# Rescheduling the split between FFN and attention: query rotations, FFN chunk 1 banks, norm steps and weight-chunk joins

A Trainium2 kernel in raw Bass, reviewed for correctness before it was run.

## The reference

~~~python
import numpy as np
import jax
import jax.numpy as jnp
def _softmax(x, axis=-1):
    return jax.nn.softmax(x, axis=axis)
def _gelu(x):
    return jax.nn.gelu(x, approximate=True)
def _silu(x):
    return jax.nn.silu(x)
def _sigmoid(x):
    return jax.nn.sigmoid(x)
def _layernorm(x, axis=-1, eps=1e-05):
    m = jnp.mean(x, axis=axis, keepdims=True)
    v = jnp.var(x, axis=axis, keepdims=True)
    return (x - m) / jnp.sqrt(v + eps)
def _scatter_add(tgt, idx, src, axis=0):
    return tgt.at[idx].add(src)
def _segment_sum(src, seg, n):
    return jax.ops.segment_sum(src, seg, n)
kernel_name = 'mk_seq_preln_d1_jaxref_r4_938cf9'
def setup_inputs(seed: int=0):
    np.random.seed(seed)
    _w = jnp.asarray
    def _L0_attn_setup():
        import jax, jax.numpy as jnp
        import numpy as np
        B, S, H = (2, 512, 512)
        NH = 16
        Q_LORA, KV_LORA = (384, 128)
        D_NOPE, D_ROPE, D_V = (128, 64, 128)
        D_QK = D_NOPE + D_ROPE
        SCALE = 1.0 / np.sqrt(D_QK)
        EPS = 1e-06
        def _freqs(seq_len):
            inv = 1.0 / 10000.0 ** (np.arange(0, D_ROPE, 2, dtype=np.float32) / D_ROPE)
            t = np.arange(seq_len, dtype=np.float32)
            f = np.outer(t, inv)
            return (jnp.asarray(np.cos(f)), jnp.asarray(np.sin(f)))
        def _rope_interleaved(x, cos, sin):
            b, s, h, d = x.shape
            xr = x.reshape(b, s, h, d // 2, 2)
            e, o = (xr[..., 0], xr[..., 1])
            c = cos[None, :, None, :]
            sn = sin[None, :, None, :]
            re = e * c - o * sn
            im = e * sn + o * c
            return jnp.stack([re, im], axis=-1).reshape(b, s, h, d)
        def _rmsnorm(x, w):
            xf = x.astype(jnp.float32)
            rms = jnp.sqrt(jnp.mean(xf * xf, axis=-1, keepdims=True) + EPS)
            return (w * (xf / rms)).astype(x.dtype)
        key = jax.random.key(seed)
        ks = jax.random.split(key, 6)
        def w(k, shape, fan_in):
            return jax.random.normal(k, shape, dtype=jnp.float32) * (1.0 / np.sqrt(fan_in))
        return {'hidden_states': jax.random.normal(ks[0], (B, S, H), dtype=jnp.float32), 'wq_a': w(ks[1], (Q_LORA, H), H), 'q_norm_w': jnp.ones((Q_LORA,), dtype=jnp.float32), 'wq_b': w(ks[2], (NH * D_QK, Q_LORA), Q_LORA), 'wkv_a': w(ks[3], (KV_LORA + D_ROPE, H), H), 'kv_norm_w': jnp.ones((KV_LORA,), dtype=jnp.float32), 'wkv_b': w(ks[4], (NH * (D_NOPE + D_V), KV_LORA), KV_LORA), 'wo': w(ks[5], (H, NH * D_V), NH * D_V)}
    _L0_attn_in = _L0_attn_setup()
    def _L0_ffn_setup():
        import jax, jax.numpy as jnp
        import numpy as np
        B, S, H, I = (1, 64, 512, 1536)
        def _quantized_matmul(x, w, scale):
            wq = w.astype(jnp.float8_e4m3fn).astype(x.dtype)
            y = jnp.einsum('bsi,io->bso', x, wq)
            return y * scale
        key = jax.random.key(seed)
        ks = jax.random.split(key, 7)
        return {'x': jax.random.normal(ks[0], (B, S, H), dtype=jnp.float32), 'gate_w': jax.random.normal(ks[1], (H, I), dtype=jnp.float32) * 0.02, 'up_w': jax.random.normal(ks[2], (H, I), dtype=jnp.float32) * 0.02, 'down_w': jax.random.normal(ks[3], (I, H), dtype=jnp.float32) * 0.02, 'gate_scale': jax.random.uniform(ks[4], (I,), dtype=jnp.float32, minval=0.5, maxval=1.5), 'up_scale': jax.random.uniform(ks[5], (I,), dtype=jnp.float32, minval=0.5, maxval=1.5), 'down_scale': jax.random.uniform(ks[6], (H,), dtype=jnp.float32, minval=0.5, maxval=1.5)}
    _L0_ffn_in = _L0_ffn_setup()
    _d = {'L0_attn_hidden_states': _L0_attn_in['hidden_states'], 'L0_attn_wq_a': _L0_attn_in['wq_a'], 'L0_attn_q_norm_w': _L0_attn_in['q_norm_w'], 'L0_attn_wq_b': _L0_attn_in['wq_b'], 'L0_attn_wkv_a': _L0_attn_in['wkv_a'], 'L0_attn_kv_norm_w': _L0_attn_in['kv_norm_w'], 'L0_attn_wkv_b': _L0_attn_in['wkv_b'], 'L0_attn_wo': _L0_attn_in['wo'], 'L0_ffn_gate_w': _L0_ffn_in['gate_w'], 'L0_ffn_up_w': _L0_ffn_in['up_w'], 'L0_ffn_down_w': _L0_ffn_in['down_w'], 'L0_ffn_gate_scale': _L0_ffn_in['gate_scale'], 'L0_ffn_up_scale': _L0_ffn_in['up_scale'], 'L0_ffn_down_scale': _L0_ffn_in['down_scale']}
    _x0 = _d['L0_attn_hidden_states']
    _d['L0_attn_hidden_states'] = jax.random.normal(jax.random.fold_in(jax.random.key(seed), 1), (8, 512, 512), dtype=_x0.dtype)
    del _x0
    return _d
def reference(L0_attn_hidden_states, L0_attn_wq_a, L0_attn_q_norm_w, L0_attn_wq_b, L0_attn_wkv_a, L0_attn_kv_norm_w, L0_attn_wkv_b, L0_attn_wo, L0_ffn_gate_w, L0_ffn_up_w, L0_ffn_down_w, L0_ffn_gate_scale, L0_ffn_up_scale, L0_ffn_down_scale):
    def _L0_attn_ref(hidden_states, wq_a, q_norm_w, wq_b, wkv_a, kv_norm_w, wkv_b, wo):
        import jax, jax.numpy as jnp
        import numpy as np
        B, S, H = (2, 512, 512)
        NH = 16
        Q_LORA, KV_LORA = (384, 128)
        D_NOPE, D_ROPE, D_V = (128, 64, 128)
        D_QK = D_NOPE + D_ROPE
        SCALE = 1.0 / np.sqrt(D_QK)
        EPS = 1e-06
        def _freqs(seq_len):
            inv = 1.0 / 10000.0 ** (np.arange(0, D_ROPE, 2, dtype=np.float32) / D_ROPE)
            t = np.arange(seq_len, dtype=np.float32)
            f = np.outer(t, inv)
            return (jnp.asarray(np.cos(f)), jnp.asarray(np.sin(f)))
        def _rope_interleaved(x, cos, sin):
            b, s, h, d = x.shape
            xr = x.reshape(b, s, h, d // 2, 2)
            e, o = (xr[..., 0], xr[..., 1])
            c = cos[None, :, None, :]
            sn = sin[None, :, None, :]
            re = e * c - o * sn
            im = e * sn + o * c
            return jnp.stack([re, im], axis=-1).reshape(b, s, h, d)
        def _rmsnorm(x, w):
            xf = x.astype(jnp.float32)
            rms = jnp.sqrt(jnp.mean(xf * xf, axis=-1, keepdims=True) + EPS)
            return (w * (xf / rms)).astype(x.dtype)
        b, s, _ = hidden_states.shape
        cos, sin = _freqs(s)
        q = hidden_states @ wq_a.T
        q = _rmsnorm(q, q_norm_w)
        q = (q @ wq_b.T).reshape(b, s, NH, D_QK)
        q_nope, q_pe = (q[..., :D_NOPE], q[..., D_NOPE:])
        kv = hidden_states @ wkv_a.T
        kv_c, k_pe = (kv[..., :KV_LORA], kv[..., KV_LORA:])
        kv_c = _rmsnorm(kv_c, kv_norm_w)
        k_pe = _rope_interleaved(k_pe[:, :, None, :], cos, sin)
        kv_x = (kv_c @ wkv_b.T).reshape(b, s, NH, D_NOPE + D_V)
        k_nope, v = (kv_x[..., :D_NOPE], kv_x[..., D_NOPE:])
        q_pe = _rope_interleaved(q_pe, cos, sin)
        qf = jnp.concatenate([q_nope, q_pe], axis=-1)
        kf = jnp.concatenate([k_nope, jnp.broadcast_to(k_pe, (b, s, NH, D_ROPE))], axis=-1)
        scores = jnp.einsum('bqhd,bkhd->bhqk', qf, kf) * SCALE
        attn = jax.nn.softmax(scores.astype(jnp.float32), axis=-1).astype(qf.dtype)
        out = jnp.einsum('bhqk,bkhd->bqhd', attn, v).reshape(b, s, NH * D_V)
        return out @ wo.T
    def _L0_ffn_ref(x, gate_w, up_w, down_w, gate_scale, up_scale, down_scale):
        import jax, jax.numpy as jnp
        import numpy as np
        B, S, H, I = (1, 64, 512, 1536)
        def _quantized_matmul(x, w, scale):
            wq = w.astype(jnp.float8_e4m3fn).astype(x.dtype)
            y = jnp.einsum('bsi,io->bso', x, wq)
            return y * scale
        gate = jax.nn.silu(_quantized_matmul(x, gate_w, gate_scale))
        up = _quantized_matmul(x, up_w, up_scale)
        fuse = gate * up
        return _quantized_matmul(fuse, down_w, down_scale)
    x = L0_attn_hidden_states
    x = x + _L0_attn_ref(_layernorm(x, axis=-1), L0_attn_wq_a, L0_attn_q_norm_w, L0_attn_wq_b, L0_attn_wkv_a, L0_attn_kv_norm_w, L0_attn_wkv_b, L0_attn_wo)
    x = x + _L0_ffn_ref(_layernorm(x, axis=-1), L0_ffn_gate_w, L0_ffn_up_w, L0_ffn_down_w, L0_ffn_gate_scale, L0_ffn_up_scale, L0_ffn_down_scale)
    return x
_drawn_inputs = setup_inputs
def setup_inputs(seed=0):
    import zlib
    import numpy as np
    out = dict(_drawn_inputs(seed))
    spreads = {'L0_attn_q_norm_w': (1.0, 0.6), 'L0_attn_kv_norm_w': (1.0, 0.2)}
    factors = {}
    for name, (base, spread) in spreads.items():
        noise = np.random.default_rng([zlib.crc32(name.encode()), seed]).standard_normal(out[name].shape)
        drawn = base * np.exp(spread * noise) if base else spread * noise
        out[name] = jnp.asarray(drawn.astype(out[name].dtype))
    for name, factor in factors.items():
        out[name] = (out[name] * factor).astype(out[name].dtype)
    return out
~~~

## The kernel before

This version passed the check below.

Parts that the change does not touch are left out, as marked.

~~~python
from contextlib import ExitStack
import concourse.bass as bass
import numpy as np
from concourse import mybir
F32 = mybir.dt.float32
F16 = mybir.dt.float16
F8 = mybir.dt.float8e4
I32 = mybir.dt.int32
U16 = mybir.dt.uint16
ALU = mybir.AluOpType
ACT = mybir.ActivationFunctionType
AX_X = mybir.AxisListType.X
P = 128
B, S, H = 8, 512, 512
NH = 16
QL, KL = 384, 128
DN, DR, DV = 128, 64, 128
DQK = DN + DR
FF = 1536
NT = S // P
NK = H // P
NQ = QL // P
NF = FF // P
HR = DR // 2
EPS_LN = 1e-5
EPS_RMS = 1e-6
XS = 2.0**6
WS = 2.0**8
QS = 2.0**6
KS = 2.0**6
SQ = 2.0**6
VS = 2.0**8
CS = 2.0**-7
FS = 2.0**4
PBOOST = 2.0**4
EXP_SCALE = float(1.0 / np.sqrt(DQK) / (SQ * KS))
LN_BOOST = float(np.log(PBOOST))
PROJ = 1.0 / (XS * WS)
QDOWN = SQ / (QS * WS)
NA = QL + KL + DR
FC = FF // 2
NC_FF = 3 * NK * FF // FC
def rounded_in(c):
    return 2 + c * (NH - 2) // NC_FF
def chunks_of(i):
    return [c for c in range(NC_FF) if rounded_in(c) == i]
LATENTS = [("q", 0), ("q", 1), ("k", 0), ("k", 1), ("q", 2), ("k", 2), ("q", 3), ("k", 3)]
N_CT = NH + 1
CHUNK_QT, CHUNK_KT, CHUNK_ROT = 2, 4, 5
N_ROT = 2 * NT
RSQRT_MAGIC = 0x5F3759DF
RSQRT_OPS = 12
def build(nc, x, w_a, w_pe, w_nope, w_k, w_v, w_o, norm_cols, kv_norm_row, w_ffn,
          gate_scale, up_scale, down_scale, ident_d, cos_d, sin_d, out):
    ctx = ExitStack()
    with ctx:
        def sb(name, shape, dt):
            return ctx.enter_context(nc.sbuf_tensor(name, shape, dt))
        def sem(name):
            return ctx.enter_context(nc.semaphore(name))
        WA = sb("WA", [P, 2, NK, QL + KL + DR], F16)
        WAB = sb("WAB", [P, 2, NH, QL], F16)
        WPE = sb("WPE", [P, 2, NQ, NH * DR], F16)
        WVO = sb("WVO", [P, 2, NH, H], F16)
        WFF = sb("WFF", [P, 3 * NK * FF], F16)
        WG = WFF[:, 0:NK * FF].rearrange("p (k f) -> p k f", k=NK)
        WU = WFF[:, NK * FF:2 * NK * FF].rearrange("p (k f) -> p k f", k=NK)
        WD = WFF[:, 2 * NK * FF:3 * NK * FF].rearrange("p (k f) -> p k f", k=NF)
# ... lines 69 to 87 left out
        ARENA_B = 109056
# ... lines 89 to 108 left out
        PH = carve(o_pbuf + 8192, F16, 2, NT, S)
        PL = carve(o_pbuf + 16384, F16, 2, NT, S)
        XN2 = carve(o_pbuf, F32, NT, H)
        TH = carve(o_pbuf, F32, 2, S)
        GT = carve(o_pbuf + 4096, F32, 2, S)
        YT = carve(o_pbuf, F32, NT, H)
        FT = carve(o_pbuf + 8192, F32, 2, S)
        FU = carve(o_pbuf + 12288, F16, 4, 2, S)
        DSC = carve(o_pbuf + 20480, F32, H)
        o_misc = take(6656)
        CT = carve(o_misc + 4608, F16, 2, S)
        o_q = take(8192)
        QA = carve(o_q, F16, 2, 2, S)
        Q1 = carve(o_q + 4096, F16, 2, S)
        KRAW = carve(o_q, F32, NT, KL + DR)
        KN, KPE = KRAW[:, :, 0:KL], KRAW[:, :, KL:KL + DR]
        KR = carve(o_q + 3072, F32, NT, DR)
        KTR = carve(o_q + 4096, F32, 4, NT * HR)
        KPN = carve(o_q + 6144, F16, NT, 2 * DR)
        KPL = carve(o_q + 7168, F16, NT, 2 * DR)
        KT = carve(take(2048), F16, 2, S)
        KV = carve(take(2048), F16, 2, NT, KL)
        KA = carve(take(1024), F16, S)
        KB = carve(take(1024), F16, S)
        QT = carve(take(6144), F16, 2, NQ, S)
        o_qpe = take(16384)
        QPE = carve(o_qpe, F16, NH, NT, 2 * DR)
        QN = carve(o_qpe + 9728, F32, NT, QL)
        JUNK = QPE.rearrange("p h t d -> p (h t d)")[:, 0:QL]
        o_xt, o_xr, o_xn = take(8192), take(8192), take(8192)
        o_pt = take(16384)
        PT = carve(o_pt, F16, 2, 2, NT, NT, P)
        TRG = carve(o_pt + 8192, F32, 2, 2, S)
        ROT_FFN = carve(o_pt, F32, 2, S)
        ROT_HEADS = carve(o_xt, F32, 2, S)
        XT = carve(o_xt, F16, 2, NK, S)
        XR = carve(o_xr, F32, NT, H)
        XN = carve(o_xn, F32, NT, H)
        XT1 = carve(o_xn, F16, 2, NT, NK, P)
        STG = carve(o_xt, F16, 2, NT, H)
        STG_FIRST = WFF[:, 3 * NK * FF - 2 * NT * H:].rearrange("p (a t h) -> p a t h", a=2, t=NT)
# ... lines 150 to 164 left out
        bank = [ctx.enter_context(nc.psum_tensor(f"bank{i}", [P, 512], F32)) for i in range(4, 8)]
        SC = ctx.enter_context(nc.psum_tensor("scores", [P, 4, 512], F32))
        BQ, BC, BO, BT = bank
        OBANK = (BO, BT, BC, BO)
        RBANK = (BO[:, :], BT[:, :])
        SETUP_KBANK = (BQ, BT, BC, BO)
        KBANK = (SC[:, 0], SC[:, 1], BQ, BT)
        QBANK = (BQ, BQ, SC[:, 2], SC[:, 3])
# ... lines 173 to 192 left out
        class Chain:
            def __init__(self, eng, name, base):
                self.eng, self.sem, self.base, self.n = eng, s[name], base, 0
            def add(self, ins):
                self.n += 1
                ins.then_inc(self.sem, 1)
            def wait(self):
                self.eng.wait_ge(self.sem, self.base + self.n)
            def link(self, ins):
                self.add(ins)
                self.wait()
        def tile(t):
            return slice(t * P, (t + 1) * P)
        def mul3(pe, dst, ls, rs, first, last):
            pe.matmul(dst, lhsT=ls(0), rhs=rs(0), start=first, stop=False)
            pe.matmul(dst, lhsT=ls(0), rhs=rs(1), start=False, stop=False)
            return pe.matmul(dst, lhsT=ls(1), rhs=rs(0), start=False, stop=last)
        def latent_banks(setup):
            q = [SC[:, t] for t in range(NT)] if setup else list(QBANK)
            return {"q": q, "k": list(SETUP_KBANK) if setup else list(KBANK)}
        def latents_order(setup):
            return [(w, t) for t in range(NT) for w in "qk"] if setup else LATENTS
        def rot_buf(n, setup):
            return (ROT_FFN if setup or n < N_ROT - 2 else ROT_HEADS)[:, n % 2]
        block = ctx.enter_context(nc.Block())
        N_A, N_PE, N_AB, N_VO = NK, NQ, NH // 4 * NQ, NH
        SETUP_N = N_A + N_PE + N_AB + N_VO
        def ab_step(m):
            hq, j = m // NQ, m % NQ
            src = SC[:, 1 + m % 3, :].rearrange("p (h n) -> p h n", h=4)
            return hq, j, src, lambda p: WAB[:, p, 4 * hq:4 * hq + 4, tile(j)], ncol[:, j:j + 1]
        def vo_step(h):
            return (BC, BO)[h % 2][:, :], lambda p: WVO[:, p, h, :], ncol[:, NQ:NQ + 1]
        @block.sync
        def _(sp):
# ... lines 228 to 233 left out
            sp.dma_start(sinT[:], sin_d.rearrange("(t p) d -> p t d", p=P)).then_inc(s["ld_const"], 16)
            sp.dma_start(gsc[:], gate_scale).then_inc(s["ld_const"], 16)
            sp.dma_start(usc[:], up_scale).then_inc(s["ld_const"], 16)
            sp.dma_start(g_kn, kv_norm_row.broadcast_to((P, KL))).then_inc(s["ld_k"], 16)
            sp.dma_start(g_k, w_k).then_inc(s["ld_k"], 16)
# ... lines 239 to 248 left out
            sp.wait_ge(s["w_psum"], N_AB + N_VO)
            sp.dma_start(XR, x[0].rearrange("(t p) d -> p t d", p=P)).then_inc(s["ld_res"], 16)
            xb = x.rearrange("b (t p) d -> b p t d", p=P)
            ob = out.rearrange("b (t p) d -> b p t d", p=P)
# ... lines 253 to 265 left out
            def prob_rows_lo(g, par, half):
# ... lines 267 to 269 left out
                sp.dma_start_transpose(PT[:, par, 1, two].rearrange("p t k q -> p (t k) q"),
                                       PL[:, par, two, :].rearrange("p t k -> p (t k)")).then_inc(p_t[par][half], 16)
            def head(i, base, par, ahead=True):
                g = base + i
                if ahead:
# ... lines 275 to 304 left out
            def batch(b, last, first=False):
# ... lines 306 to 308 left out
                for i in range(NH):
# ... lines 310 to 312 left out
                    if i == 0 and not first:
                        sp.wait_ge(s["stored"], b * (16 * NT))
                        sp.dma_start(XR, xb[bass.ds(b, 1)].rearrange("a p t d -> (a p) t d")).then_inc(s["ld_res"], 16)
                    if i == 1 - sooner and not last:
                        next_input(b)
# ... lines 318 to 342 left out
        def _(pe):
            def absorbed_weights(m):
# ... lines 345 to 347 left out
                if m < 3:
                    pe.wait_ge(s["xtl"], m + 2)
                else:
                    pe.wait_ge(s["w_lo"], N_A + N_PE + m - 2)
# ... lines 352 to 367 left out
            def x_transposes(u, t, src):
# ... lines 369 to 371 left out
                m.then_inc(s["xtp"], 1)
            def latent(which, t, setup=False):
                xt = (lambda p, k: XT[:, p, k, tile(t)]) if setup else (lambda p, k: XT1[:, p, t, k, :])
                c0, c1 = (0, QL) if which == "q" else (QL, NA)
# ... lines 376 to 379 left out
            def setup_latents(t):
                pe.wait_ge(s["xth"], t + 1)
                pe.wait_ge(s["xtl"], t + 1)
                latent("q", t, True)
                latent("k", t, True)
# ... lines 385 to 407 left out
            def setup_keys_and_rotated():
                key_transposes(0)
                for n in range(N_ROT):
# ... lines 411 to 415 left out
                    if n == NT - 1:
                        absorb(0, 0)
            def rotated_ahead(a, n):
                if n == 0:
                    pe.wait_ge(s["ktl"], a + 1)
# ... lines 421 to 507 left out
            def attention(b, last, first):
                base = b * NH
                if first:
                    absorb(1, 1)
                    pe.wait_ge(s["ka"], 1)
                    pe.wait_ge(s["kb"], 1)
                    pe.wait_ge(s["w_lo"], SETUP_N)
                else:
                    rotated_ahead(b, N_ROT - 2)
                scores(b, 0, 0)
                absorb(2, base + 2)
                if not first:
                    rotated_ahead(b, N_ROT - 1)
                head_step(b, 0, 1)
                with pe.Fori(1, NH // 2 - 1) as pair:
                    head_step(b, pair, 0)
                    head_step(b, pair, 1)
                final = NH // 2 - 1
                scores(b, final, 0)
                values(b, final - 1, 1)
                lat = (b + 1) * (2 * NT)
                if not last:
                    pe.wait_ge(s["xt1"], (b + 1) * 64)
                    pe.wait_ge(s["qal"], base + NH)
                    latent("q", 0)
                project_out(b, final - 1, 1)
# ... lines 534 to 556 left out
            def ffn(b, last):
                u = b + 1
                for t in range(NT):
                    if not last:
                        pe.wait_ge(s["lat"], (b + 1) * (2 * NT) + (3, 4, 5, 7)[t])
                    x_transposes(u, t, XN2)
                def first_gate_up():
                    pe.wait_ge(s["xth"], u * NT + NT - 1)
                    pe.wait_ge(s["xtl"], u * NT + NT - 1)
                    for c0, c1 in ((0, 3 * P), (3 * P, S)):
                        if c0:
                            pe.wait_ge(s["xth"], u * NT + NT)
                            pe.wait_ge(s["xtl"], u * NT + NT)
                        for w, dst in ((WG, BQ), (WU, BC)):
                            for k in range(NK):
                                for p in range(2):
                                    m = pe.matmul(dst[:, c0:c1], lhsT=w[:, k, 0:P], rhs=XT[:, p, k, c0:c1],
                                                  start=(k == 0 and p == 0), stop=(k == NK - 1 and p == 1))
                            if c0:
                                m.then_inc(s["gu"], 1)
                def gate_up(c):
                    n = b * NF + c
                    for w, dst, freed in ((WG, BQ, "gt"), (WU, BC, "ft")):
                        pe.wait_ge(s[freed], n)
                        for k in range(NK):
                            for p in range(2):
                                m = pe.matmul(dst[:, :], lhsT=w[:, k, tile(c)], rhs=XT[:, p, k, :],
                                              start=(k == 0 and p == 0), stop=(k == NK - 1 and p == 1))
                        m.then_inc(s["gu"], 1)
                def down(c):
                    n = b * NF + c
                    pe.wait_ge(s["fh"], n + 1)
                    pe.wait_ge(s["fl"], n + 1)
                    for t in range(NT):
# ... lines 591 to 593 left out
                        if c == NF - 1:
                            m.then_inc(s["dn"], 1)
                    if c < NF - 1:
                        m.then_inc(s["dn"], 1)
                first_gate_up()
                for c in range(1, NF):
                    gate_up(c)
                    if c >= 2:
                        down(c - 2)
                    if not last:
                        if c == CHUNK_QT:
                            q_transposes(b + 1, 0, BO)
                            q_transposes(b + 1, 1, BT)
                        if c == CHUNK_QT + 1:
                            pe.wait_ge(s["qtl"], (b + 1) * NT + 1)
                            q_transposes(b + 1, 2, BO)
                            pe.wait_ge(s["qtl"], (b + 1) * NT + 2)
                            q_transposes(b + 1, 3, BT)
                        if c == CHUNK_KT:
                            key_transposes(b + 1)
                        if CHUNK_ROT <= c < CHUNK_ROT + N_ROT - 2:
                            rotated_ahead(b + 1, c - CHUNK_ROT)
                if not last:
                    pe.wait_ge(s["gt"], (b + 1) * NF)
                    absorb(0, (b + 1) * NH)
                down(NF - 2)
                if not last:
                    absorb(1, (b + 1) * NH + 1)
                down(NF - 1)
            def batch(b, last, first=False):
                attention(b, last, first)
# ... lines 625 to 649 left out
        def _(act):
            def absorbed_hi(m):
                act.wait_ge(s["w_psum"], m + 1)
                _, _, src, dst, scale = ab_step(m)
                act.activation(dst(0), src, ACT.Copy, scale=scale).then_inc(s["w_hi"], 1)
            def output_hi(h):
                act.wait_ge(s["w_psum"], N_AB + h + 1)
                src, dst, scale = vo_step(h)
                act.activation(dst(0), src, ACT.Copy, scale=scale).then_inc(s["w_hi"], 1)
            def round_chunk(c):
                k = c % 2
# ... lines 661 to 663 left out
                if c >= 2:
                    act.wait_ge(s["f_bw"], c - 1)
                act.activation(f_b8[k], f_ring[k], ACT.Copy, scale=0.5, saturate=False).then_inc(s["f_b"], 1)
                act.wait_ge(s["f_a"], c + 1)
                if c >= 18:
# ... lines 669 to 671 left out
                if c >= 2:
                    act.wait_ge(s["f_free"], c - 1)
                act.activation(f_b16[k], f_b8[k], ACT.Copy, scale=2.0).then_inc(s["f_bw"], 1)
            def x_hi(u):
                for t in range(NT):
                    act.wait_ge(s["xtp"], u * NT + t + 1)
                    act.activation(XT[:, 0, :, tile(t)], SC[:, t, :].rearrange("p (k n) -> p k n", k=NK), ACT.Copy,
                                   scale=XS).then_inc(s["xth"], 1)
            def latent(a, i, setup=False):
                which, t = latents_order(setup)[i]
                n, raw = (QL, QN[:, t, :]) if which == "q" else (KL, KRAW[:, t, :])
# ... lines 683 to 690 left out
            def kv_hi(a):
                act.wait_ge(s["kn"], a + 1)
                act.activation(KV[:, 0], KN, ACT.Copy, scale=KS).then_inc(s["kvh"], 1)
            def kpe_hi(a):
                act.wait_ge(s["kr"], a + 1)
                for half in range(2):
                    act.activation(KPN[:, :, half * DR:(half + 1) * DR], KR, ACT.Copy).then_inc(s["kph"], 1)
            def q_hi(a, t, src):
                act.wait_ge(s["qtp"], a * NT + t + 1)
                act.activation(QT[:, 0, :, tile(t)], src[:, 0:QL].rearrange("p (k n) -> p k n", k=NQ), ACT.Copy,
                               scale=QS).then_inc(s["qth"], 1)
            def keys_turned(a):
                act.wait_ge(s["ktp"], a + 1)
                act.activation(KT[:, 0, :], BO[:, :], ACT.Copy, scale=KS).then_inc(s["kth"], 1)
                act.wait_ge(s["kpp"], a + 1)
                act.activation(KA, BT[:, 0:256].bitcast(F16), ACT.Copy).then_inc(s["ka"], 1)
            def rot_hi(a, n, setup=False):
                half, t = n // NT, n % NT
                act.wait_ge(s["rot"], a * 2 * N_ROT + 2 * n + 2)
                act.activation(QPE[:, half * 8:half * 8 + 8, t, DR * (t % 2):DR * (t % 2) + DR],
                               rot_buf(n, setup).rearrange("p (h d) -> p h d", h=NH // 2), ACT.Copy).then_inc(s["qpeh"], 1)
            def setup_rotated():
                for n in range(N_ROT):
# ... lines 714 to 718 left out
            def qa_hi(g, par):
                act.wait_ge(s["qap"], g + 1)
                act.activation(QA[:, par, 0, :], BQ[:, :], ACT.Copy, scale=QDOWN).then_inc(s["qah"], 1)
            def probs(g, par, first):
                for t in range(NT):
# ... lines 724 to 728 left out
                    act.activation(PH[:, par, t, :], SC[:, t, :], ACT.Exp, scale=EXP_SCALE,
                                   bias=shift[:, t:t + 1]).then_inc(s["ph"], 1)
            def head_step(i, base, par, first=False, ahead=True, chunks=()):
                g = base + i
                probs(g, par, first)
# ... lines 734 to 739 left out
            def attention(b, last, first):
                base = b * NH
                if first:
                    qa_hi(base + 1, 1)
                else:
                    act.wait_ge(s["yo"], b * NT)
                probs(base, 0, True)
                qa_hi(base + 2, 0)
                if not first:
                    rot_hi(b, N_ROT - 2)
                probs(base + 1, 1, False)
                if not first:
                    rot_hi(b, N_ROT - 1)
                qa_hi(base + 3, 1)
                if first:
                    for i in range(2, NH - 2):
                        head_step(i, base, i % 2, chunks=chunks_of(i))
                else:
                    with act.Fori(1, NH // 2 - 1) as pair:
                        i = pair * 2
                        head_step(i, base, 0)
                        head_step(i + 1, base, 1)
                for k in range(2):
                    i = NH - 2 + k
                    head_step(i, base, k, ahead=False, chunks=chunks_of(i) if first else ())
                    if not last:
                        latent(b + 1, k)
                if not last:
                    for i in range(2, 2 * NT):
                        latent(b + 1, i)
            def ffn(b, last):
                def tanh(c):
                    par = c % 2
                    act.wait_ge(s["gu"], 2 * (b * NF + c) + 1)
                    act.activation(TH[:, par, :], BQ[:, :], ACT.Tanh, scale=gsc[:, c:c + 1]).then_inc(s["th"], 1)
                def fused_hi(c):
                    act.wait_ge(s["ft"], b * NF + c + 1)
                    if c >= 4:
                        act.wait_ge(s["dn"], b * (NF - 1 + NT) + c - 3)
                    act.activation(FU[:, c % 4, 0, :], FT[:, c % 2, :], ACT.Copy).then_inc(s["fh"], 1)
                for c in range(NF):
                    n = c - 1 - CHUNK_ROT
                    tanh(c)
                    if not last:
                        if 0 <= n < N_ROT - 2:
                            rot_hi(b + 1, n)
                        if c == CHUNK_QT + 1:
                            kpe_hi(b + 1)
                    fused_hi(c)
                    if not last:
                        if c == CHUNK_QT:
                            kv_hi(b + 1)
                            q_hi(b + 1, 0, BO)
                            q_hi(b + 1, 1, BT)
                        if c == CHUNK_QT + 1:
                            q_hi(b + 1, 2, BO)
# ... lines 796 to 808 left out
            for k in range(N_A):
                act.activation(WA[:, 0, k, :], g_a[:, k, :], ACT.Copy, scale=WS).then_inc(s["w_hi"], 1)
            x_hi(0)
            act.wait_ge(s["ld_pe"], 16)
            act.wait_ge(s["c_cols"], 4)
            for j in range(N_PE):
                act.activation(WPE[:, 0, j, :], g_pe[:, j, :], ACT.Copy,
                               scale=ncol[:, j:j + 1]).then_inc(s["w_hi"], 1)
            latent(0, 0, True)
            latent(0, 1, True)
# ... lines 819 to 833 left out
        def _(dve):
            def split_lo(dst, src, scale, hi):
                return dve.scalar_tensor_tensor(out=dst, in0=src, scalar=scale, in1=hi, op0=ALU.mult, op1=ALU.subtract)
            def weights_lo(n, src, dst, scale):
                dve.wait_ge(s["w_hi"], n + 1)
                split_lo(dst(1), src, scale, dst(0)).then_inc(s["w_lo"], 1)
            def round_chunk(c):
                k = c % 2
# ... lines 842 to 844 left out
                dve.tensor_scalar(f_a8[k], f_ring[k], 240.0, -240.0, ALU.min, ALU.max,
                                  saturate=False).then_inc(s["f_a"], 1)
            def join_chunk(c):
                k = c % 2
                dve.wait_ge(s["f_bw"], c + 1)
# ... lines 850 to 870 left out
            LN_N = 9 + RSQRT_OPS
# ... lines 872 to 888 left out
            def x_lo(u):
                for t in range(NT):
                    dve.wait_ge(s["xth"], u * NT + t + 1)
                    split_lo(XT[:, 1, :, tile(t)], SC[:, t, :].rearrange("p (k n) -> p k n", k=NK), XS,
                             XT[:, 0, :, tile(t)]).then_inc(s["xtl"], 1)
            LN1_N = 22
            def next_norm(b, part):
                done = (0, 2, 4, 10, 15, 22)[part]
                ch = Chain(dve, "ln1_chain", b * LN1_N + done)
                ve, y, t = rs_v[:, 0:NT], rs_y[:, 0:NT], rs_t[:, 0:NT]
                def newton():
                    ch.link(dve.tensor_tensor(t, y, y, ALU.mult))
                    ch.link(dve.scalar_tensor_tensor(out=t, in0=t, scalar=-0.5, in1=ve, op0=ALU.mult, op1=ALU.mult))
                    ch.link(dve.scalar_tensor_tensor(out=y, in0=t, scalar=1.5, in1=y, op0=ALU.add, op1=ALU.mult))
                if part < 2:
                    dve.wait_ge(s["ld_x"], b * 32 + 32)
                    for k in (2 * part, 2 * part + 1):
                        ch.add(dve.bn_stats(bn[:, k, :], XN[:, k, :]))
                    ch.wait()
                elif part == 2:
                    ch.add(dve.memset(rs_t[:, 0:NT], 0.0))
                    for k in range(NT):
                        ch.add(dve.bn_aggr(mv[:, k, :], bn[:, k, :]))
                    ch.wait()
                    ch.link(dve.tensor_scalar(ve, mv[:, :, 1], EPS_LN, None, ALU.add))
                elif part == 3:
                    ch.link(dve.tensor_scalar(t.bitcast(I32), ve.bitcast(I32), 1, None, ALU.logical_shift_right))
                    ch.link(dve.tensor_scalar(y.bitcast(I32), t.bitcast(I32), -1.0, float(RSQRT_MAGIC), ALU.mult, ALU.add))
                    newton()
                else:
                    newton()
                    newton()
                    ch.link(dve.tensor_scalar(rs_x[:], y, XS, None, ALU.mult))
                assert done + ch.n == (2, 4, 10, 15, 22)[part]
            def latents_norm(a):
                dve.wait_ge(s["ssq"], (a + 1) * 2 * NT)
                ch = Chain(dve, "rms_chain", a * RSQRT_OPS)
                rsqrt(ch, ss[:, :, :], 2 * NT, EPS_RMS)
                assert ch.n == RSQRT_OPS
                dve.wait_ge(s["lat"], (a + 1) * 2 * NT)
            def keys_norm(a):
# ... lines 930 to 955 left out
            def q_lo(a, t, src):
                dve.wait_ge(s["qth"], a * NT + t + 1)
                split_lo(QT[:, 1, :, tile(t)], src[:, 0:QL].rearrange("p (k n) -> p k n", k=NQ), QS,
                         QT[:, 0, :, tile(t)]).then_inc(s["qtl"], 1)
            def rot_products(a, n, src):
                t = n % NT
                dve.wait_ge(s["qpp"], a * N_ROT + n + 1)
# ... lines 963 to 969 left out
                r.then_inc(s["rot4"], 1)
            def rot_lo(a, n, setup=False):
                half, t = n // NT, n % NT
                heads = slice(half * 8, half * 8 + 8)
# ... lines 974 to 977 left out
            def keys_turned(a):
                dve.wait_ge(s["kth"], a + 1)
                split_lo(KT[:, 1, :], BO[:, :], KS, KT[:, 0, :]).then_inc(s["ktl"], 1)
                dve.wait_ge(s["ka"], a + 1)
                dve.tensor_copy(KB, BT[:, 256:512].bitcast(F16)).then_inc(s["kb"], 1)
            def setup_rotated():
                for n in range(N_ROT):
# ... lines 985 to 992 left out
            def qa_lo(g, par):
                dve.wait_ge(s["qah"], g + 1)
                split_lo(QA[:, par, 1, :], BQ[:, :], QDOWN, QA[:, par, 0, :]).then_inc(s["qal"], 1)
            def maxima(g):
                for t in range(NT):
# ... lines 998 to 1002 left out
            def sums_of_head(g, par):
                dve.wait_ge(s["ex"], NT * g + NT)
                dve.tensor_scalar(dsum[:], esum[:, par, :], KS * VS * CS, None, ALU.mult).then_inc(s["den"], 1)
                dve.wait_ge(s["den"], g + 1)
                dve.reciprocal(rden[:], dsum[:]).then_inc(s["rden"], 1)
            def context(n, cols, src=BC):
                dve.wait_ge(s["ctp"], n + 1)
                dve.tensor_scalar(CT[:, 0, cols], src[:, cols], CS, None, ALU.mult).then_inc(s["cth"], 1)
                dve.wait_ge(s["cth"], n + 1)
                split_lo(CT[:, 1, cols], src[:, cols], CS, CT[:, 0, cols]).then_inc(s["ctl"], 1)
# ... lines 1013 to 1018 left out
            def head_step(i, b, par, ahead=True, chunks=(), part=None):
                g, n = b * NH + i, b * N_CT + i
                for c in chunks:
                    round_chunk(c)
                maxima(g)
                sums_of_head(g - 1, 1 - par)
                if part is not None:
                    next_norm(b, part)
                context(n - 1, slice(0, S))
                if chunks:
                    join_chunk(chunks[0])
                for t in range(NT):
                    add_out(g - 1, t)
                if ahead:
                    qa_lo(g + 2, par)
                for c in chunks[1:]:
                    join_chunk(c)
            def attention(b, last, first):
                base = b * NH
                if first:
                    qa_lo(base + 1, 1)
                else:
                    rot_products(b, N_ROT - 2, RBANK[0])
                maxima(base)
                qa_lo(base + 2, 0)
                if not first:
                    rot_products(b, N_ROT - 1, RBANK[1])
                    rot_lo(b, N_ROT - 2)
                dve.wait_ge(s["ld_res"], base + 16)
                head_step(1, b, 1)
                if not first:
                    rot_lo(b, N_ROT - 1)
                start = 2 if first else 3
                for i in range(2, NH):
                    part = i - start if 0 <= i - start < 5 and not last else None
                    head_step(i, b, i % 2, ahead=i < NH - 2, chunks=chunks_of(i) if first else (), part=part)
            def last_of_attention(b):
                g, u = b * NH + NH - 1, b + 1
                sums_of_head(g, 1)
                for half in range(2):
                    context(b * N_CT + NH - 1 + half, slice(2 * half * P, 2 * half * P + 2 * P), (BC, BQ)[half])
                ch = Chain(dve, "ln_chain", u * LN_N)
                for t in range(NT):
# ... lines 1062 to 1069 left out
                rsqrt(ch, mv[:, :, 1], NT, EPS_LN)
                assert ch.n == LN_N
                dve.wait_ge(s["pl"], (b + 1) * 2 * NH)
                layer_norm(XN2, XR, u)
            def ffn(b, last):
                def tile_step(c):
                    n, par = b * NF + c, c % 2
                    dve.wait_ge(s["th"], n + 1)
                    dve.scalar_tensor_tensor(out=GT[:, par, :], in0=TH[:, par, :], scalar=1.0, in1=BQ[:, :],
                                             op0=ALU.add, op1=ALU.mult).then_inc(s["gt"], 1)
                    dve.wait_ge(s["gt"], n + 1)
                    dve.wait_ge(s["gu"], 2 * n + 2)
                    if c >= 2:
                        dve.wait_ge(s["fl"], n - 1)
                    dve.scalar_tensor_tensor(out=FT[:, par, :], in0=BC[:, :], scalar=usc[:, c:c + 1],
                                             in1=GT[:, par, :], op0=ALU.mult, op1=ALU.mult).then_inc(s["ft"], 1)
                for c in range(NF):
                    tile_step(c)
                    if last:
                        continue
                    n = c - CHUNK_ROT
                    if c == 0:
                        latents_norm(b + 1)
# ... lines 1093 to 1095 left out
                    if c == CHUNK_QT:
                        keys_rotate(b + 1)
                        q_lo(b + 1, 0, BO)
                        q_lo(b + 1, 1, BT)
                    if c == CHUNK_QT + 1:
                        keys_lo(b + 1)
                        q_lo(b + 1, 2, BO)
                        q_lo(b + 1, 3, BT)
                    if c == CHUNK_KT:
                        keys_turned(b + 1)
                    if 1 <= n <= N_ROT - 2:
                        rot_lo(b + 1, n - 1)
                    if 0 <= n < N_ROT - 2:
                        rot_products(b + 1, n, RBANK[n % 2])
                if not last:
                    qa_lo((b + 1) * NH, 0)
                dve.wait_ge(s["ld_dsc"], b * 16 + 16)
                for t in range(NT):
                    dve.wait_ge(s["dn"], b * (NF - 1 + NT) + NF - 1 + t + 1)
                    dve.scalar_tensor_tensor(out=YT[:, t], in0=SC[:, t, :], scalar=1.0 / FS, in1=DSC, op0=ALU.mult,
                                             op1=ALU.mult).then_inc(s["yt"], 1)
# ... lines 1117 to 1156 left out
        def _(pool):
            def rotate(a, n, setup=False):
                pool.wait_ge(s["rot4"], a * N_ROT + n + 1)
                if n >= 2:
# ... lines 1161 to 1165 left out
            def head(g, par):
                for half in range(2):
# ... lines 1168 to 1170 left out
                    pool.tensor_tensor(PL[:, par, two, :], P32[:, two, :], PH[:, par, two, :],
                                       ALU.subtract).then_inc(s["pl"], 1)
            def next_norm(b, t, stg):
                n = b * 2 * NT + 2 * t
                if t == 0:
# ... lines 1176 to 1181 left out
                pool.tensor_copy(stg[:, 0, t, :], XN[:, t, :]).then_inc(s["xs"], 1)
                pool.wait_ge(s["xs"], n + 1)
                pool.tensor_tensor(stg[:, 1, t, :], XN[:, t, :], stg[:, 0, t, :], ALU.subtract).then_inc(s["xs"], 1)
            def attention(b, last, first):
                base = b * NH
                if not first:
                    rotate(b, N_ROT - 2)
                start = 6 if first else 7
                stg = STG_FIRST if first else STG
                for i in range(NH):
                    head(base + i, i % 2)
                    if i == 0 and not first:
                        rotate(b, N_ROT - 1)
                    if 0 <= i - start < NT and not last:
                        next_norm(b, i - start, stg)
            def ffn(b, last):
                for c in range(NF):
                    n = c - CHUNK_ROT
                    pool.wait_ge(s["fh"], b * NF + c + 1)
                    pool.tensor_tensor(FU[:, c % 4, 1, :], FT[:, c % 2, :], FU[:, c % 4, 0, :],
                                       ALU.subtract).then_inc(s["fl"], 1)
                    if 0 <= n < N_ROT - 2 and not last:
                        rotate(b + 1, n)
                for t in range(NT):
                    pool.wait_ge(s["yt"], b * NT + t + 1)
                    pool.tensor_tensor(XR[:, t, :], XR[:, t, :], YT[:, t], ALU.add).then_inc(s["yo"], 1)
            def batch(b, last, first=False):
                attention(b, last, first)
# ... lines 1210 to 1226 left out
def kernel(**inputs):
# ... lines 1228 to 1231 left out
    def add(name, a):
        a = np.ascontiguousarray(a)
        arrays[name] = a
        args.append(nc.dram_tensor(name, a.shape, mybir.dt.from_np(a.dtype), kind="ExternalInput").ap())
# ... lines 1236 to 1255 left out
    args.append(nc.dram_tensor("out", (B, S, H), F32, kind="ExternalOutput").ap())
# ... lines 1257 to 1260 left out
~~~

## The change

The change shortens stalls where a batch passes from attention to the FFN and back. FFN chunk 1 gets its own PSUM banks, `BO` and `BT`, so its gate and up matmuls need not wait for chunk 0 to be consumed, and the first gate/up pass starts once two token tiles are ready. Five query rotations now run under the FFN and three in the first heads of the next attention. The next batch's layer-norm steps, the residual-load wait and the FFN weight joins are moved later within a head so that they do not hold up the VectorE critical path.

~~~diff
--- before.py
+++ after.py
@@ -47,8 +47,9 @@
 LATENTS = [("q", 0), ("q", 1), ("k", 0), ("k", 1), ("q", 2), ("k", 2), ("q", 3), ("k", 3)]
 N_CT = NH + 1
 CHUNK_QT, CHUNK_KT, CHUNK_ROT = 2, 4, 5
 N_ROT = 2 * NT
+N_ROT_FFN = 5
 RSQRT_MAGIC = 0x5F3759DF
 RSQRT_OPS = 12
 def build(nc, x, w_a, w_pe, w_nope, w_k, w_v, w_o, norm_cols, kv_norm_row, w_ffn,
           gate_scale, up_scale, down_scale, ident_d, cos_d, sin_d, out):
@@ -211,10 +212,14 @@
             q = [SC[:, t] for t in range(NT)] if setup else list(QBANK)
             return {"q": q, "k": list(SETUP_KBANK) if setup else list(KBANK)}
         def latents_order(setup):
             return [(w, t) for t in range(NT) for w in "qk"] if setup else LATENTS
+        def GBANK(c):
+            return BO if c == 1 else BQ
+        def UBANK(c):
+            return BT if c == 1 else BC
         def rot_buf(n, setup):
-            return (ROT_FFN if setup or n < N_ROT - 2 else ROT_HEADS)[:, n % 2]
+            return (ROT_FFN if setup or n < N_ROT_FFN else ROT_HEADS)[:, n % 2]
         block = ctx.enter_context(nc.Block())
         N_A, N_PE, N_AB, N_VO = NK, NQ, NH // 4 * NQ, NH
         SETUP_N = N_A + N_PE + N_AB + N_VO
         def ab_step(m):
@@ -512,13 +517,14 @@
                     pe.wait_ge(s["ka"], 1)
                     pe.wait_ge(s["kb"], 1)
                     pe.wait_ge(s["w_lo"], SETUP_N)
                 else:
-                    rotated_ahead(b, N_ROT - 2)
+                    rotated_ahead(b, N_ROT_FFN)
                 scores(b, 0, 0)
                 absorb(2, base + 2)
                 if not first:
-                    rotated_ahead(b, N_ROT - 1)
+                    for n in range(N_ROT_FFN + 1, N_ROT):
+                        rotated_ahead(b, n)
                 head_step(b, 0, 1)
                 with pe.Fori(1, NH // 2 - 1) as pair:
                     head_step(b, pair, 0)
                     head_step(b, pair, 1)
@@ -560,14 +566,11 @@
                     if not last:
                         pe.wait_ge(s["lat"], (b + 1) * (2 * NT) + (3, 4, 5, 7)[t])
                     x_transposes(u, t, XN2)
                 def first_gate_up():
-                    pe.wait_ge(s["xth"], u * NT + NT - 1)
-                    pe.wait_ge(s["xtl"], u * NT + NT - 1)
-                    for c0, c1 in ((0, 3 * P), (3 * P, S)):
-                        if c0:
-                            pe.wait_ge(s["xth"], u * NT + NT)
-                            pe.wait_ge(s["xtl"], u * NT + NT)
+                    for c0, c1 in ((0, 2 * P), (2 * P, S)):
+                        pe.wait_ge(s["xth"], u * NT + c1 // P)
+                        pe.wait_ge(s["xtl"], u * NT + c1 // P)
                         for w, dst in ((WG, BQ), (WU, BC)):
                             for k in range(NK):
                                 for p in range(2):
                                     m = pe.matmul(dst[:, c0:c1], lhsT=w[:, k, 0:P], rhs=XT[:, p, k, c0:c1],
@@ -575,10 +578,11 @@
                             if c0:
                                 m.then_inc(s["gu"], 1)
                 def gate_up(c):
                     n = b * NF + c
-                    for w, dst, freed in ((WG, BQ, "gt"), (WU, BC, "ft")):
-                        pe.wait_ge(s[freed], n)
+                    for w, dst, freed in ((WG, GBANK(c), "gt"), (WU, UBANK(c), "ft")):
+                        if c >= 2:
+                            pe.wait_ge(s[freed], n if c > 2 else n - 1)
                         for k in range(NK):
                             for p in range(2):
                                 m = pe.matmul(dst[:, :], lhsT=w[:, k, tile(c)], rhs=XT[:, p, k, :],
                                               start=(k == 0 and p == 0), stop=(k == NK - 1 and p == 1))
@@ -601,8 +605,9 @@
                     if c >= 2:
                         down(c - 2)
                     if not last:
                         if c == CHUNK_QT:
+                            pe.wait_ge(s["ft"], b * NF + 2)
                             q_transposes(b + 1, 0, BO)
                             q_transposes(b + 1, 1, BT)
                         if c == CHUNK_QT + 1:
                             pe.wait_ge(s["qtl"], (b + 1) * NT + 1)
@@ -610,9 +615,9 @@
                             pe.wait_ge(s["qtl"], (b + 1) * NT + 2)
                             q_transposes(b + 1, 3, BT)
                         if c == CHUNK_KT:
                             key_transposes(b + 1)
-                        if CHUNK_ROT <= c < CHUNK_ROT + N_ROT - 2:
+                        if CHUNK_ROT <= c < CHUNK_ROT + N_ROT_FFN:
                             rotated_ahead(b + 1, c - CHUNK_ROT)
                 if not last:
                     pe.wait_ge(s["gt"], (b + 1) * NF)
                     absorb(0, (b + 1) * NH)
@@ -745,12 +750,13 @@
                     act.wait_ge(s["yo"], b * NT)
                 probs(base, 0, True)
                 qa_hi(base + 2, 0)
                 if not first:
-                    rot_hi(b, N_ROT - 2)
+                    rot_hi(b, N_ROT_FFN)
                 probs(base + 1, 1, False)
                 if not first:
-                    rot_hi(b, N_ROT - 1)
+                    for n in range(N_ROT_FFN + 1, N_ROT):
+                        rot_hi(b, n)
                 qa_hi(base + 3, 1)
                 if first:
                     for i in range(2, NH - 2):
                         head_step(i, base, i % 2, chunks=chunks_of(i))
@@ -770,9 +776,9 @@
             def ffn(b, last):
                 def tanh(c):
                     par = c % 2
                     act.wait_ge(s["gu"], 2 * (b * NF + c) + 1)
-                    act.activation(TH[:, par, :], BQ[:, :], ACT.Tanh, scale=gsc[:, c:c + 1]).then_inc(s["th"], 1)
+                    act.activation(TH[:, par, :], GBANK(c)[:, :], ACT.Tanh, scale=gsc[:, c:c + 1]).then_inc(s["th"], 1)
                 def fused_hi(c):
                     act.wait_ge(s["ft"], b * NF + c + 1)
                     if c >= 4:
                         act.wait_ge(s["dn"], b * (NF - 1 + NT) + c - 3)
@@ -780,9 +786,9 @@
                 for c in range(NF):
                     n = c - 1 - CHUNK_ROT
                     tanh(c)
                     if not last:
-                        if 0 <= n < N_ROT - 2:
+                        if 0 <= n < N_ROT_FFN:
                             rot_hi(b + 1, n)
                         if c == CHUNK_QT + 1:
                             kpe_hi(b + 1)
                     fused_hi(c)
@@ -892,9 +898,9 @@
                     split_lo(XT[:, 1, :, tile(t)], SC[:, t, :].rearrange("p (k n) -> p k n", k=NK), XS,
                              XT[:, 0, :, tile(t)]).then_inc(s["xtl"], 1)
             LN1_N = 22
             def next_norm(b, part):
-                done = (0, 2, 4, 10, 15, 22)[part]
+                done = (0, 2, 4, 9, 15)[part]
                 ch = Chain(dve, "ln1_chain", b * LN1_N + done)
                 ve, y, t = rs_v[:, 0:NT], rs_y[:, 0:NT], rs_t[:, 0:NT]
                 def newton():
                     ch.link(dve.tensor_tensor(t, y, y, ALU.mult))
@@ -909,18 +915,18 @@
                     ch.add(dve.memset(rs_t[:, 0:NT], 0.0))
                     for k in range(NT):
                         ch.add(dve.bn_aggr(mv[:, k, :], bn[:, k, :]))
                     ch.wait()
+                elif part == 3:
                     ch.link(dve.tensor_scalar(ve, mv[:, :, 1], EPS_LN, None, ALU.add))
-                elif part == 3:
                     ch.link(dve.tensor_scalar(t.bitcast(I32), ve.bitcast(I32), 1, None, ALU.logical_shift_right))
                     ch.link(dve.tensor_scalar(y.bitcast(I32), t.bitcast(I32), -1.0, float(RSQRT_MAGIC), ALU.mult, ALU.add))
                     newton()
                 else:
                     newton()
                     newton()
                     ch.link(dve.tensor_scalar(rs_x[:], y, XS, None, ALU.mult))
-                assert done + ch.n == (2, 4, 10, 15, 22)[part]
+                assert done + ch.n == (2, 4, 9, 15, 22)[part]
             def latents_norm(a):
                 dve.wait_ge(s["ssq"], (a + 1) * 2 * NT)
                 ch = Chain(dve, "rms_chain", a * RSQRT_OPS)
                 rsqrt(ch, ss[:, :, :], 2 * NT, EPS_RMS)
@@ -1021,37 +1027,40 @@
                 for c in chunks:
                     round_chunk(c)
                 maxima(g)
                 sums_of_head(g - 1, 1 - par)
-                if part is not None:
+                if part in (0, 1, 2):
                     next_norm(b, part)
                 context(n - 1, slice(0, S))
-                if chunks:
-                    join_chunk(chunks[0])
+                if i == 1:
+                    dve.wait_ge(s["ld_res"], b * NH + 16)
                 for t in range(NT):
                     add_out(g - 1, t)
                 if ahead:
                     qa_lo(g + 2, par)
-                for c in chunks[1:]:
+                if part in (2, 3):
+                    next_norm(b, part + 1)
+                for c in chunks:
                     join_chunk(c)
             def attention(b, last, first):
                 base = b * NH
                 if first:
                     qa_lo(base + 1, 1)
                 else:
-                    rot_products(b, N_ROT - 2, RBANK[0])
+                    rot_products(b, N_ROT_FFN, RBANK[N_ROT_FFN % 2])
                 maxima(base)
                 qa_lo(base + 2, 0)
                 if not first:
-                    rot_products(b, N_ROT - 1, RBANK[1])
-                    rot_lo(b, N_ROT - 2)
-                dve.wait_ge(s["ld_res"], base + 16)
+                    rot_products(b, N_ROT_FFN + 1, RBANK[(N_ROT_FFN + 1) % 2])
+                    rot_lo(b, N_ROT_FFN)
+                    rot_products(b, N_ROT_FFN + 2, RBANK[N_ROT_FFN % 2])
                 head_step(1, b, 1)
                 if not first:
-                    rot_lo(b, N_ROT - 1)
+                    for n in range(N_ROT_FFN + 1, N_ROT):
+                        rot_lo(b, n)
                 start = 2 if first else 3
                 for i in range(2, NH):
-                    part = i - start if 0 <= i - start < 5 and not last else None
+                    part = i - start if 0 <= i - start < 4 and not last else None
                     head_step(i, b, i % 2, ahead=i < NH - 2, chunks=chunks_of(i) if first else (), part=part)
             def last_of_attention(b):
                 g, u = b * NH + NH - 1, b + 1
                 sums_of_head(g, 1)
@@ -1074,15 +1083,15 @@
             def ffn(b, last):
                 def tile_step(c):
                     n, par = b * NF + c, c % 2
                     dve.wait_ge(s["th"], n + 1)
-                    dve.scalar_tensor_tensor(out=GT[:, par, :], in0=TH[:, par, :], scalar=1.0, in1=BQ[:, :],
+                    dve.scalar_tensor_tensor(out=GT[:, par, :], in0=TH[:, par, :], scalar=1.0, in1=GBANK(c)[:, :],
                                              op0=ALU.add, op1=ALU.mult).then_inc(s["gt"], 1)
                     dve.wait_ge(s["gt"], n + 1)
                     dve.wait_ge(s["gu"], 2 * n + 2)
                     if c >= 2:
                         dve.wait_ge(s["fl"], n - 1)
-                    dve.scalar_tensor_tensor(out=FT[:, par, :], in0=BC[:, :], scalar=usc[:, c:c + 1],
+                    dve.scalar_tensor_tensor(out=FT[:, par, :], in0=UBANK(c)[:, :], scalar=usc[:, c:c + 1],
                                              in1=GT[:, par, :], op0=ALU.mult, op1=ALU.mult).then_inc(s["ft"], 1)
                 for c in range(NF):
                     tile_step(c)
                     if last:
@@ -1102,11 +1111,11 @@
                         q_lo(b + 1, 2, BO)
                         q_lo(b + 1, 3, BT)
                     if c == CHUNK_KT:
                         keys_turned(b + 1)
-                    if 1 <= n <= N_ROT - 2:
+                    if 1 <= n <= N_ROT_FFN:
                         rot_lo(b + 1, n - 1)
-                    if 0 <= n < N_ROT - 2:
+                    if 0 <= n < N_ROT_FFN:
                         rot_products(b + 1, n, RBANK[n % 2])
                 if not last:
                     qa_lo((b + 1) * NH, 0)
                 dve.wait_ge(s["ld_dsc"], b * 16 + 16)
@@ -1184,24 +1193,25 @@
                 pool.tensor_tensor(stg[:, 1, t, :], XN[:, t, :], stg[:, 0, t, :], ALU.subtract).then_inc(s["xs"], 1)
             def attention(b, last, first):
                 base = b * NH
                 if not first:
-                    rotate(b, N_ROT - 2)
+                    rotate(b, N_ROT_FFN)
                 start = 6 if first else 7
                 stg = STG_FIRST if first else STG
                 for i in range(NH):
                     head(base + i, i % 2)
                     if i == 0 and not first:
-                        rotate(b, N_ROT - 1)
+                        for n in range(N_ROT_FFN + 1, N_ROT):
+                            rotate(b, n)
                     if 0 <= i - start < NT and not last:
                         next_norm(b, i - start, stg)
             def ffn(b, last):
                 for c in range(NF):
                     n = c - CHUNK_ROT
                     pool.wait_ge(s["fh"], b * NF + c + 1)
                     pool.tensor_tensor(FU[:, c % 4, 1, :], FT[:, c % 2, :], FU[:, c % 4, 0, :],
                                        ALU.subtract).then_inc(s["fl"], 1)
-                    if 0 <= n < N_ROT - 2 and not last:
+                    if 0 <= n < N_ROT_FFN and not last:
                         rotate(b + 1, n)
                 for t in range(NT):
                     pool.wait_ge(s["yt"], b * NT + t + 1)
                     pool.tensor_tensor(XR[:, t, :], XR[:, t, :], YT[:, t], ALU.add).then_inc(s["yo"], 1)
~~~

## The check

The check is the build for the chip, then a run in the instruction-level simulator with its race detector on. The run must end, and the outputs must be finite and agree with the reference within bounds. The ways it can end:

A. it passes
B. a data race: two accesses to the same memory (SBUF, PSUM or DRAM) that nothing orders, a PSUM bank conflict among them
C. a semaphore race: a wait that different increments can meet, or an increment or clear that is not ordered with a wait and can change what the wait sees
D. deadlock or hang: instructions wait on each other for ever, whether the build finds the cycle, the simulator stops, or the run times out
E. NaN or inf turns up in an output or on the way
F. wrong values: finite, but they differ from the reference by more than the check allows
G. a read of memory that was never written or still holds another tile's data, or an access out of bounds
H. the build refuses the kernel: no space, an operand or instruction that the hardware rules do not allow, or a check of the builder such as low-precision accumulation
I. the chip stops the program with an error

## The review, before the run

**Arena overlap of rotation scratch and probabilities (least trusted).** `TRG = carve(o_pt + 8192, F32, 2, 2, S)` lies over `PT` for parity 1. One parity of `PT` takes 2·4·4·128·2 = 8192 bytes. `PT[:, 1, 0]` (hi) is therefore o_pt+8192..12287 and `PT[:, 1, 1]` (lo) is the next 4096. Each `TRG` slot is 2·512·4 = 4096 bytes. If slots go by `n % 2`, rotation 6 uses exactly the bytes of `PT[:, 1, 0]`, and 5 and 7 use `PT[:, 1, 1]`.

Head 1 of every later batch has SP transpose `PH[:, 1]` into `PT[:, 1, 0]`. Pool's `rotate(b, 6)` must have finished reading `TRG` slot 0 by then.

- Before: Pool ran `rotate(b, N_ROT - 2)` ahead of `head(base, 0)`. ACT ran `rot_hi(b, 6)`, which waits on `rot`, ahead of `probs(base + 1, 1, False)`. So `ph` for head 1 implied that rotation 6 had been read.
- After: Pool runs `rotate(b, 5)`, `head(base, 0)`, `rotate(b, 6)`, `rotate(b, 7)`, `head(base + 1, 1)`. ACT runs `rot_hi(b, 5)`, `probs(base + 1)`, and only then `rot_hi(b, 6)`.

The other paths into `ph` of head 1 do not close this:
- `maxima(base + 1)` follows `rot_products(b, 7)`. Reusing slot 1 needs only rotation 5 finished.
- `rot_lo(b, 5)` covers only rotation 5.
- A wait on `pl` of head 0 is satisfied before Pool reaches `rotate(b, 6)`.

The lo transposes are safe, because `pl` of head 1 comes after `rotate(b, 7)` in Pool order. The hi transposes look unordered against Pool's read. An SP wait in the lines left out (a full `qpel` or `rot` count before head 1) would save them. The old order needed none, and `QPE` for heads 8–15 is not needed that early.

**Chunk 1 in `BO`/`BT`.** The last readers are `add_out` on DVE and, for `BT`, ACT's latent ("k", 3).
- `x_transposes` waits only for `lat` + 7. However, ACT's latents precede `x_hi`, and PE waits `xth` = u·4+4 before chunk 1. Safe.
- Chunk 2 returns to `BQ`/`BC` and waits `n - 1` = b·12+1, so chunk 0 is consumed. Chunk 3 waits b·12+3. Safe.
- `q_transposes` into `BO`/`BT` gains `pe.wait_ge(s["ft"], b * NF + 2)`, which covers the reads of chunk 1. Safe.
- `TH[:, 0]` is rewritten by `tanh(2)` after `gu` of chunk 2, which followed `gt` of chunk 0. Safe.

**`first_gate_up`.** Waits are +2 and +4 for two 256-column halves. The first half's accumulation is complete before the second `start` in the same bank. `gu` still rises by 2.

**Rotation counts.** FFN handles n = 0..4 on PE and DVE at c = 5..9, with hi and lo at c = 6..10. Attention handles 5, 6, 7 in that order on every engine. `RBANK[5 % 2]` is `BT`, 6 uses `BO`, 7 uses `BT`. `ROT_HEADS[:, 1]` is shared by 5 and 7, and `rot_lo(b, 5)` precedes head 1.

**Deadlock.** `qa_lo(base + 3)` waits for ACT after `rot_hi(b, 7)`. That needs `rot_products(b, 7)` and `rot_lo(b, 5)`, both issued by DVE before `head_step(1)`. No cycle.

**Norm chain.** The parts add 2, 2, 5, 6, 7, giving 2, 4, 9, 15, 22, which matches the asserts. Parts 0..4 run over four heads and finish before Pool's `next_norm`.

**Joins and `ld_res`.** Chunk c's rounding depends on earlier joins from previous heads, so joining at the end of the head adds no cycle. The `ld_res` wait, b·16+16, still precedes the first `add_out`.

**Numerics and shapes** are unchanged; no new operand form or allocation appears.

Chances: A 0.29, B 0.60, C 0.02, D 0.04, E 0.01, F 0.02, G 0.01, H 0.01, I 0.00.

Forecast: B.

## The result

The version failed with a data race.

~~~text
RaceCondition: Single-core race (core 0)
WRITE(arena) without proper synchronization with prior op READ(arena) which is Pool instruction #97, but this WRITE is only synchronized with Pool instructions through #96. The current op is SDMA packets on HWDGE queue of SP (qSPDynamicHW) engines 0,1,2,3,4,5,6,7,8,9,10,11,12,13,14,15 (#148 on engine 0).
Prior Instruction I-10038 :  PL TensorTensor wait:S[qpel]>=R[Pool_tmp_10035] out=[dt.float32@arena_set+17024:[[27264, 128], [2, 256]]] in=[dt.float32@arena_set+25216:[[27264, 128], [2, 256]], dt.float32@arena_set+25729:[[27264, 128], [2, 256]]] op=AluOpType.subtract  update:S[rot]++1
Current Instruction I-474 :  SP DmaTransposeAnt out=[dt.float16@arena_set+50432:[[54528, 128], [128, 8], [1, 128]]] in=[dt.float16@arena_set+6144:[[54528, 128], [1, 1024]]] tile_src_rows=16 tile_src_cols=128  update:S[p_t10]+=16
~~~

## The repair

A later version passed the same check. Against the failing version:

~~~diff
--- before.py
+++ after.py
@@ -308,18 +308,20 @@
                     sp.dma_start_transpose(XT1[:, p, two].rearrange("p t k q -> p (t k) q"),
                                            stg[:, p, two, :].rearrange("p t h -> p (t h)")).then_inc(s["xt1"], 16)
             def batch(b, last, first=False):
                 base = b * NH
                 sooner = 1 if first else 0
                 stg = STG_FIRST if first else STG
                 for i in range(NH):
                     if i == 6:
                         sp.wait_ge(s["qpel"], (b + 1) * N_ROT)
+                    if i == 1 and not first:
+                        sp.wait_ge(s["rot"], (b + 1) * 2 * N_ROT)
                     head(i, base, i % 2, ahead=i < NH - 2)
                     if i == 0 and not first:
                         sp.wait_ge(s["stored"], b * (16 * NT))
                         sp.dma_start(XR, xb[bass.ds(b, 1)].rearrange("a p t d -> (a p) t d")).then_inc(s["ld_res"], 16)
                     if i == 1 - sooner and not last:
                         next_input(b)
                     if i in (11 - sooner, 12 - sooner) and not last:
                         turn_input(b, i - (11 - sooner), stg)
                     if first:
~~~

## Why

**The shared bytes.** The arena hands the same bytes to two uses: `PT = carve(o_pt, F16, 2, 2, NT, NT, P)` and `TRG = carve(o_pt + 8192, F32, 2, 2, S)`.

- The write's destination is `arena_set+50432` in float16, which is byte 100864. It covers 8·128 elements, or 2048 bytes. It signals `p_t10` and its source is byte 12288, which fits `PH[:, 1]` with `o_pbuf` at 0. This is the transpose of the first half of the hi probabilities, parity 1, into `PT[:, 1, 0]`.
- Pool's first operand starts at `arena_set+25216` in float32, which is also byte 100864. With `o_pt + 8192` at 100864, this is `TRG` slot 0.
- The second operand starts at byte 102916, just past this transpose. The transpose of the other half would cover it.
- Pool's output is at byte 68096. That is 3·8192 below `o_pt` = 92672, so it is `o_xt`, slot 0 of `ROT_HEADS`.

`rot_buf` returns `ROT_HEADS` only for n ≥ 5, and slot 0 only for even n. The reading instruction is therefore rotation 6.

**How the order was lost.** Before the change, Pool ran `rotate(b, N_ROT - 2)`, rotation 6, ahead of head 0. ACT ran `rot_hi(b, N_ROT - 2)`, which waits on `rot`, ahead of `probs(base + 1, 1, False)`. The `ph` increments of head 1 therefore already implied that rotation 6 had been read.

After the change, Pool runs `rotate(b, N_ROT_FFN)` (rotation 5), then `head(base, 0)`, and only then 6 and 7 in `for n in range(N_ROT_FFN + 1, N_ROT):`. ACT runs `rot_hi(b, N_ROT_FFN)`, then `probs(base + 1, 1, False)`, and only then the same loop. The hi probabilities of head 1 can be ready, and transposed by SP, while rotation 6 has not yet read `TRG`.

The tool reports the write as ordered only through Pool #96, while the read is #97. That fits the code, where the Pool work just before rotation 6 is the last subtraction of head 0.

The failing version did hold `sp.wait_ge(s["qpel"], (b + 1) * N_ROT)`, which the repair prints as context. It stands at `i == 6`, too late for head 1.

The lo transposes of head 1 do not have this gap. They read `PL` of head 1, which Pool writes after `rotate(b, 7)`.

**The repair.** It adds `if i == 1 and not first:` and `sp.wait_ge(s["rot"], (b + 1) * 2 * N_ROT)` before SP's `head(1, …)`. Each rotation raises `rot` twice, and `rot_hi` waits for `a * 2 * N_ROT + 2 * n + 2`. At n = 7 that equals (b + 1)·16, so the wait is met only when every rotation of batch b, 6 included, has completed.

This is a real order between reader and writer, so it cures the fault. `not first` fits because batch 0 performs no rotation inside attention. The repair has no unrelated lines.

Rotation 6 alone would need only b·16 + 14. That smaller count was not run.

**Not settled.** The evidence does not show the exact waits in SP's hi transposes, whose lines are left out. The cost of the new wait is also not shown.

## On a chip

Yes, it could do harm. If the transpose lands first, rotation 6 computes with float16 probabilities read as float32, and rotated queries of heads 8–15 for token tile 2 are wrong. This rests on the code and on the Trainium skill, "Trainium Architecture — The Big Picture", which calls unsynchronised concurrent access to the same memory a real hazard; how often the timing would collide is not shown.

## The review in hindsight

The review was right in letter and in place. The deciding step was to lay `TRG` over `PT` in bytes ("rotation 6 uses exactly the bytes of `PT[:, 1, 0]`") and then compare the old and new order on Pool and ACT, where `rot_hi(b, 6)` had moved behind `probs(base + 1)`.

It also closed the other paths one by one. It noted that "A wait on `pl` of head 0 is satisfied before Pool reaches `rotate(b, 6)`", which agrees with the tool's boundary between Pool #96 and #97. It separated the lo transposes, ordered by `pl` of head 1, from the hi transposes, which were not.

Its one reservation was an SP wait in lines left out. A full `qpel` wait exists but stands at `i == 6`, and the repair added the very kind it named, a full `rot` count before head 1.

The slot was stated with an "if". `rot_buf` together with the input and output addresses in the tool message now removes that condition for rotation 6.

## What to carry to other kernels

When work moves later on one engine, list every buffer that it reads and find who writes those bytes next, under every name the arena gives them. An order may have held only because another engine waited for that work on its way to a different signal. Moving that wait behind the signal can remove the order without touching either access. Compute byte ranges per slot and per parity, since here one half of the same buffer stayed ordered and the other did not.
